# Node-chunk stages moved one turn behind the edge turns, with schedule and window bases read as one row per turn

A Trainium2 kernel in raw Bass, reviewed for correctness before it was run.

## The reference

~~~python
import numpy as np
import jax
import jax.numpy as jnp
def _softmax(x, axis=-1):
    return jax.nn.softmax(x, axis=axis)
def _gelu(x):
    return jax.nn.gelu(x, approximate=True)
def _silu(x):
    return jax.nn.silu(x)
def _sigmoid(x):
    return jax.nn.sigmoid(x)
def _layernorm(x, axis=-1, eps=1e-05):
    m = jnp.mean(x, axis=axis, keepdims=True)
    v = jnp.var(x, axis=axis, keepdims=True)
    return (x - m) / jnp.sqrt(v + eps)
def _scatter_add(tgt, idx, src, axis=0):
    return tgt.at[idx].add(src)
def _segment_sum(src, seg, n):
    return jax.ops.segment_sum(src, seg, n)
kernel_name = 'mk_gnn_ffn_d1_gnn_r8_d3c4bd'
def setup_inputs(seed: int=0):
    np.random.seed(seed)
    _w = jnp.asarray
    def _rec_inputs():
        import jax
        import jax.numpy as jnp
        _gk = jax.random.key(seed)
        x = -0.0002117 + 1 * jax.random.normal(jax.random.fold_in(_gk, 1), (6250, 256), jnp.float32)
        src = jax.random.randint(jax.random.fold_in(_gk, 2), (100000,), 0, 6250, jnp.int32)
        dst = jnp.minimum((6250 * jax.random.uniform(jax.random.fold_in(_gk, 3), (100000,)) ** 2.0).astype(jnp.int32), 49999)
        _o = jnp.argsort(dst, stable=True)
        src = src[_o]
        dst = dst[_o]
        edge_weight = jax.random.uniform(jax.random.fold_in(_gk, 12), (100000,), jnp.float32, 0.0, 1)
        return (x, src, dst, edge_weight)
    x, src, dst, edge_weight = _rec_inputs()
    def _L0_gnn_setup():
        import jax, jax.numpy as jnp
        import numpy as np
        N_NODES = 12500
        N_EDGES = 400000
        D_IN = 256
        D_OUT = 256
        key = jax.random.key(seed)
        k1, k2, k3, k4, k5 = jax.random.split(key, 5)
        inputs = jax.random.normal(k1, (N_NODES, D_IN), dtype=jnp.float32)
        init_range = np.sqrt(6.0 / (D_IN + D_OUT)).astype(np.float32)
        weight = jax.random.uniform(k2, (D_IN, D_OUT), dtype=jnp.float32, minval=-init_range, maxval=init_range)
        edge_src = jax.random.randint(k3, (N_EDGES,), 0, N_NODES, dtype=jnp.int32)
        edge_dst = jax.random.randint(k4, (N_EDGES,), 0, N_NODES, dtype=jnp.int32)
        edge_vals = jax.random.uniform(k5, (N_EDGES,), dtype=jnp.float32)
        return {'inputs': inputs, 'weight': weight, 'edge_src': edge_src, 'edge_dst': edge_dst, 'edge_vals': edge_vals}
    _L0_gnn_all = _L0_gnn_setup()
    _L0_gnn_in = {k: v for k, v in _L0_gnn_all.items() if k in ('weight',)}
    del _L0_gnn_all
    def _L0_ffn_setup():
        import math
        import jax, jax.numpy as jnp
        import numpy as np
        CAPACITY_FACTOR = 1.25
        TOP_K = 2
        LN_EPS = 1e-05
        def _layer_norm(x, gamma, beta):
            mu = jnp.mean(x, axis=-1, keepdims=True)
            var = jnp.var(x, axis=-1, keepdims=True)
            return (x - mu) * jax.lax.rsqrt(var + LN_EPS) * gamma + beta
        key = jax.random.key(seed)
        ks = jax.random.split(key, 4)
        B, S, D, F, E = (8, 512, 256, 512, 8)
        x = jax.random.normal(ks[0], (B, S, D), dtype=jnp.float32)
        Wr = jax.random.normal(ks[1], (D, E), dtype=jnp.float32) / np.sqrt(D)
        br = jnp.zeros((E,), jnp.float32)
        W1 = jax.random.normal(ks[2], (E, D, F), dtype=jnp.float32) / np.sqrt(D)
        b1 = jnp.zeros((E, F), jnp.float32)
        W2 = jax.random.normal(ks[3], (E, F, D), dtype=jnp.float32) / np.sqrt(F)
        b2 = jnp.zeros((E, D), jnp.float32)
        gamma = jnp.ones((D,), jnp.float32)
        beta = jnp.zeros((D,), jnp.float32)
        return {'x': x, 'Wr': Wr, 'br': br, 'W1': W1, 'b1': b1, 'W2': W2, 'b2': b2, 'gamma': gamma, 'beta': beta}
    _L0_ffn_all = _L0_ffn_setup()
    _L0_ffn_in = {k: v for k, v in _L0_ffn_all.items() if k in ('Wr', 'br', 'W1', 'b1', 'W2', 'b2', 'gamma', 'beta')}
    del _L0_ffn_all
    return {'x': x, 'src': src, 'dst': dst, 'edge_weight': edge_weight, 'L0_gnn_weight': _L0_gnn_in['weight'], 'L0_ffn_Wr': _L0_ffn_in['Wr'], 'L0_ffn_br': _L0_ffn_in['br'], 'L0_ffn_W1': _L0_ffn_in['W1'], 'L0_ffn_b1': _L0_ffn_in['b1'], 'L0_ffn_W2': _L0_ffn_in['W2'], 'L0_ffn_b2': _L0_ffn_in['b2'], 'L0_ffn_gamma': _L0_ffn_in['gamma'], 'L0_ffn_beta': _L0_ffn_in['beta']}
def reference(x, src, dst, edge_weight, L0_gnn_weight, L0_ffn_Wr, L0_ffn_br, L0_ffn_W1, L0_ffn_b1, L0_ffn_W2, L0_ffn_b2, L0_ffn_gamma, L0_ffn_beta):
    import jax
    import jax.numpy as jnp
    def _L0_gnn_ref(inputs, weight, edge_src, edge_dst, edge_vals):
        import jax, jax.numpy as jnp
        import numpy as np
        N_NODES = 12500
        N_EDGES = 400000
        D_IN = 256
        D_OUT = 256
        x = inputs @ weight
        msgs = edge_vals[:, None] * x[edge_src]
        out = jax.ops.segment_sum(msgs, edge_dst, num_segments=inputs.shape[0])
        return jax.nn.relu(out)
    def _L0_ffn_ref(x, Wr, br, W1, b1, W2, b2, gamma, beta):
        import math
        import jax, jax.numpy as jnp
        import numpy as np
        CAPACITY_FACTOR = 1.25
        TOP_K = 2
        LN_EPS = 1e-05
        def _layer_norm(x, gamma, beta):
            mu = jnp.mean(x, axis=-1, keepdims=True)
            var = jnp.var(x, axis=-1, keepdims=True)
            return (x - mu) * jax.lax.rsqrt(var + LN_EPS) * gamma + beta
        B, S, D = x.shape
        E = Wr.shape[1]
        N = B * S
        K = TOP_K
        logits = jnp.mean(x, axis=1) @ Wr + br
        routing_weights = jax.nn.softmax(logits, axis=-1)
        capacity = float(math.ceil(N * CAPACITY_FACTOR / E))
        expected_loads = routing_weights.sum(axis=0) * (N / B)
        scale = jnp.where(expected_loads > capacity, capacity / expected_loads, 1.0)
        routing_weights = jax.nn.softmax(routing_weights * scale, axis=-1)
        rw_tok = jnp.broadcast_to(routing_weights[:, None, :], (B, S, E)).reshape(N, E)
        top_w, top_i = jax.lax.top_k(rw_tok, K)
        top_w = jax.nn.softmax(top_w, axis=-1)
        xf = x.reshape(N, D)
        h = jax.nn.gelu(jnp.einsum('nd,edf->enf', xf, W1) + b1[:, None, :], approximate=False)
        y = jnp.einsum('enf,efd->end', h, W2) + b2[:, None, :]
        w_dense = jnp.zeros((N, E), x.dtype).at[jnp.arange(N)[:, None], top_i].add(top_w)
        out = jnp.einsum('ne,end->nd', w_dense, y).reshape(B, S, D)
        out = _layer_norm(out + x, gamma, beta)
        return out
    x = x + _L0_gnn_ref(_layernorm(x, axis=-1), L0_gnn_weight, src, dst, edge_weight)
    x = x + _L0_ffn_ref(_layernorm(x, axis=-1)[None], L0_ffn_Wr, L0_ffn_br, L0_ffn_W1, L0_ffn_b1, L0_ffn_W2, L0_ffn_b2, L0_ffn_gamma, L0_ffn_beta)[0]
    return x
_drawn_inputs = setup_inputs
def setup_inputs(seed=0):
    import zlib
    import numpy as np
    out = dict(_drawn_inputs(seed))
    spreads = {'L0_ffn_br': (0.0, 0.1),
     'L0_ffn_b1': (0.0, 0.523),
     'L0_ffn_b2': (0.0, 0.352),
     'L0_ffn_gamma': (1.0, 0.2),
     'L0_ffn_beta': (0.0, 0.1)}
    factors = {'L0_ffn_Wr': 8.0}
    for name, (base, spread) in spreads.items():
        noise = np.random.default_rng([zlib.crc32(name.encode()), seed]).standard_normal(out[name].shape)
        drawn = base * np.exp(spread * noise) if base else spread * noise
        out[name] = jnp.asarray(drawn.astype(out[name].dtype))
    for name, factor in factors.items():
        out[name] = (out[name] * factor).astype(out[name].dtype)
    return out
~~~

## The kernel before

This version passed the check below.

Parts that the change does not touch are left out, as marked.

~~~python
import concourse.bass as bass
from concourse import mybir
from contextlib import ExitStack
from functools import partial
F32 = mybir.dt.float32
F32R = mybir.dt.float32r
I32 = mybir.dt.int32
U32 = mybir.dt.uint32
ALU = mybir.AluOpType
ACT = mybir.ActivationFunctionType
AX = mybir.AxisListType
P = 128
NODES, D, EDGES = 6250, 256, 100000
FF, EXPERTS, TOPK = 512, 8, 2
KD = D // P
KF = FF // P
EPS = 1e-5
CAPACITY = float(-(-NODES * 5 // (4 * EXPERTS)))
GROUP, GROUPS, SETS = 2, 4, 4
BATCH = GROUP * GROUPS
TURN = 2 * BATCH
SLOTS = SETS * BATCH
AHEAD = SETS - 1
FULL = EDGES // P
LEFT = EDGES - FULL * P
TURNS = -(-(FULL + 1) // TURN)
TILES = TURNS * TURN
ROWCH = FULL // P
ROWREST = FULL - ROWCH * P
ROWTAIL = TILES - ROWCH * P
WIN = 64
WIDE = 512
WIDES = -(-NODES // WIDE)
COLS = WIDES * WIDE
CH = 2
CHW = CH * P
CHUNKS = -(-NODES // CHW)
NT = CHUNKS * CH
NFULL = NODES // P
NREST = NODES - NFULL * P
HT = TOPK * KF
PAIRS = HT // 2
def gnn_moe(nc, x, src, dst, edge_w, gnn_w, wr, br, w1, b1, w2, b2, gamma, beta, out):
    ctx = ExitStack()
    with ctx:
        def sb(name, shape, dt, stack=ctx):
            return stack.enter_context(nc.sbuf_tensor(name, shape, dt))
        def sem(name):
            return ctx.enter_context(nc.semaphore(name))
# ... lines 50 to 56 left out
        shift1 = sb("shift1", [P, NT], F32)
        gamma_bc = sb("gamma_bc", [P, D], F32)
        beta_bc = sb("beta_bc", [P, D], F32)
        wr_sb = sb("wr_sb", [P, KD, EXPERTS], F32)
        br_sb = sb("br_sb", [1, EXPERTS], F32)
        colsum = sb("colsum", [P, KD, CHUNKS], F32)
        plan = sb("plan", [1, 2, TURNS + 1], I32)
        planf = sb("planf", [1, 4, TURNS + 1], F32)
        back = sb("back", [1, TILES // GROUP], F32)
        misplaced = sb("misplaced", [1, 1], I32)
        route = sb("route", [1, 32, EXPERTS], F32)
        chosen = sb("chosen", [1, TOPK], I32)
        msum = sb("msum", [P, KD], F32)
        mixw = sb("mixw", [P, TOPK], F32)
# ... lines 71 to 121 left out
        ps = ctx.enter_context(nc.psum_tensor("ps", [P, 8, 512], F32))
# ... lines 123 to 135 left out
        var_ready, std_ready, scale_ready = sem("var_ready"), sem("std_ready"), sem("scale_ready")
        group_normed, onehot_ready = sem("group_normed"), sem("onehot_ready")
        batch_free, sums_free, group_summed = sem("batch_free"), sem("sums_free"), sem("group_summed")
        add_step = sem("add_step")
        scale_step = sem("scale_step")
        wide_hot, wide_hot_free, wide_summed, wide_free, wide_step = (
            sem(n) for n in ("wide_hot", "wide_hot_free", "wide_summed", "wide_free", "wide_step"))
        edges_done = sem("edges_done")
        staged, y_ready, x1_ready, nstep, nvar, nstd, xn_ready, xn_turned, xnT_ready = (
            sem(n) for n in ("staged", "y_ready", "x1_ready", "nstep", "nvar", "nstd", "xn_ready", "xn_turned", "xnT_ready"))
        turn_added = sem("turn_added")
        zero_ready, agg_zeroed = sem("zero_ready"), sem("agg_zeroed")
        msum_ready, logits_ready, exp_in, exp_out, experts_known, mix_spread = (
            sem(n) for n in ("msum_ready", "logits_ready", "exp_in", "exp_out", "experts_known", "mix_spread"))
        w1_in, w2_in, b_in, w1_split, w2_split, raw_used = (
            sem(n) for n in ("w1_in", "w2_in", "b_in", "w1_split", "w2_split", "raw_used"))
        b_ready = sem("b_ready")
        xsplit_h, xsplit, xsplit_free, l1_done, l1_free, gelu_done, gelu_free = (
            sem(n) for n in ("xsplit_h", "xsplit", "xsplit_free", "l1_done", "l1_free", "gelu_done", "gelu_free"))
        hsplit_h, hsplit, h_free, l2_done, l2_free = (
            sem(n) for n in ("hsplit_h", "hsplit", "h_free", "l2_done", "l2_free"))
        zstep, zvar, zrstd, zscale, zn_done, zpool, out_ready, z_free = (
            sem(n) for n in ("zstep", "zvar", "zrstd", "zscale", "zn_done", "zpool", "out_ready", "z_free"))
        stored = sem("stored")
        def hold(eng, name, s, value):
            eng.wait_ge(s, value)
            eng.sem_inc(turns[name], 1)
        def sum_slot(s, g):
            return ps[:, s, g * KD * WIN:(g + 1) * KD * WIN].rearrange("p (k m) -> p k m", k=KD)
        def planned(eng, u):
            c = eng.value_load(plan[0:1, 0, bass.ds(u, 1)], min_val=0, max_val=CHUNKS - 1)
            return c, eng.value_load(plan[0:1, 1, bass.ds(u, 1)], min_val=0, max_val=1)
        def turns_of(eng, turn):
            turn(0, 0)
            with eng.Fori(0, TURNS // 2) as i:
                turn(2 * i + 1, 2)
                turn(2 * i + 2, 0)
        block = ctx.enter_context(nc.Block())
        last_edges = slice(EDGES - P, EDGES)
        def edge_rows(a):
            return a[0:FULL * P].rearrange("(t e) -> t e", e=P)
        def load_tail(eng, raw, a, s):
            eng.dma_start(raw[ROWREST:ROWTAIL, ROWCH, :],
                          a[last_edges].rearrange("(o e) -> o e", o=1).to_broadcast([ROWTAIL - ROWREST, P])).then_inc(s, 16)
        @block.sync
        def _(sp):
# ... lines 182 to 195 left out
            sp.dma_start(x1[:, 0:NFULL, :], x[0:NFULL * P, :].rearrange("(n p) d -> p n d", p=P)).then_inc(x_in, 16)
            sp.dma_start(x1[0:NREST, NFULL, :], x[NFULL * P:NODES, :]).then_inc(x_in, 16)
            sp.wait_ge(experts_known, 1)
            ids = [sp.value_load(chosen[0:1, e:e + 1], min_val=0, max_val=EXPERTS - 1) for e in range(TOPK)]
            for e in range(TOPK):
                sp.dma_start(w1_raw[:, e, :, :],
                             w1[bass.ds(ids[e], 1), :, :].rearrange("o (k p) f -> p (o k) f", k=KD)).then_inc(w1_in, 16)
            for e in range(TOPK):
                sp.dma_start(b1_sb[:, e, :],
                             b1[bass.ds(ids[e], 1), :].rearrange("o (t p) -> p (o t)", p=P),
                             allow_slow_non_contiguous=True).then_inc(b_in, 16)
                sp.dma_start(b2_sb[:, e, :], b2[bass.ds(ids[e], 1), :].to_broadcast([P, D])).then_inc(b_in, 16)
            for e in range(TOPK):
                sp.dma_start(w2_raw[:, e, :, :],
                             w2[bass.ds(ids[e], 1), :, :].rearrange("o (t p) d -> p (o t) d", t=KF)).then_inc(w2_in, 16)
            def store(c, par):
                sp.wait_ge(out_ready, c + 1)
# ... lines 213 to 217 left out
            with sp.Fori(0, CHUNKS // 2) as i:
                store(2 * i, 0)
                store(2 * i + 1, 1)
            sp.wait_ge(out_ready, CHUNKS)
            sp.dma_start(out[NFULL * P:NODES, :], zn[0:NREST, 0, 0, :]).then_inc(stored, 16)
            sp.wait_ge(stored, 16 * CHUNKS)
        @block.gpsimd
        def _(pool):
            nc.gpsimd.memset(ident[:, :], 0.0).then_inc(pool_init, 1)
            pool.wait_ge(pool_init, 1)
            nc.gpsimd.affine_select(out=ident[:, :], in_=ident[:, :], compare_op=ALU.not_equal, fill=1.0, base=0,
                                    pattern=[[-1, P]], channel_multiplier=1).then_inc(ident_ready, 1)
            nc.gpsimd.iota(iota_i[:, :], [[1, WIDE]], base=0, channel_multiplier=0).then_inc(iota_ready, 1)
            nc.gpsimd.memset(aggT[:, :, COLS // 2:3 * COLS // 4], 0.0).then_inc(agg_zeroed, 1)
            def gather_turn(u, s0):
                for h in range(2):
                    hold(pool, "pool", ids_ready, 2 * u + h + 1)
                    for t in range((s0 + h) * BATCH, (s0 + h + 1) * BATCH):
                        nc.gpsimd.indirect_dma_start(
                            rows[:, t, :], None, x[:, :],
                            bass.IndirectOffsetOnAxis(ap=slot_id[:, t:t + 1], axis=0)).then_inc(gathered[t // GROUP], 16)
            turns_of(pool, gather_turn)
            pool.wait_ge(experts_known, 1)
            nc.gpsimd.memset(minus_half[:, :], -0.5).then_inc(pool_init, 1)
# ... lines 242 to 249 left out
            def finish(c, par):
# ... lines 251 to 257 left out
                nc.gpsimd.tensor_tensor(zn[:, par, :, :], zn[:, par, :, :],
                                        gamma_bc[:, :].unsqueeze(1).to_broadcast([P, CH, D]), ALU.mult).then_inc(zpool, 1)
                pool.wait_ge(zpool, c + 1)
                nc.gpsimd.tensor_tensor(zn[:, par, :, :], zn[:, par, :, :], zskip[:, par, :, :],
# ... lines 262 to 271 left out
        def _(act):
            act.wait_ge(zero_ready, 1)
            for k in range(KD):
                nc.scalar.copy(aggT[:, k, 0:COLS // 2], zero[:, 0:1].to_broadcast([P, COLS // 2])).then_inc(agg_zeroed, 1)
            act.wait_ge(src_ready, 1)
            for h in range(AHEAD):
                nc.scalar.copy(slot_id[:, h * BATCH:(h + 1) * BATCH],
                               src_id[:, h * BATCH:(h + 1) * BATCH]).then_inc(ids_ready, 1)
            nc.scalar.activation(warm[:, :], zero[:, :], ACT.Sqrt)
            act.wait_ge(setup_done, 1)
            def batch_std(n, s):
                act.wait_ge(var_ready, n + 1)
                nc.scalar.activation(small[:, s, 4, :], small[:, s, 3, :], ACT.Sqrt, bias=epsc[:, 0:1],
                                     scale=1.0 / D).then_inc(std_ready, 1)
            def norm_rows(n, s):
                act.wait_ge(scale_ready, n + 1)
                for t in range(s * BATCH, (s + 1) * BATCH):
                    i = nc.scalar.activation(rows[:, t, :], rows[:, t, :], ACT.Identity,
                                             bias=small[:, s, 7, t % BATCH:t % BATCH + 1],
                                             scale=small[:, s, 6, t % BATCH:t % BATCH + 1])
                    if t % GROUP == GROUP - 1:
                        i.then_inc(group_normed, 1)
                act.wait_ge(batch_free, n + SETS)
                act.sem_inc(turns["act"], 1)
                s = (s + AHEAD) % SETS
                nc.scalar.copy(slot_id[:, s * BATCH:(s + 1) * BATCH],
                               src_id[:, bass.ds(BATCH * (n + AHEAD), BATCH)]).then_inc(ids_ready, 1)
            def stage_chunk(c):
                nc.scalar.copy(stage[:, :, :], aggT[:, :, bass.ds(c * CHW, CHW)]).then_inc(staged, 1)
            def node_std(c):
                act.wait_ge(nvar, c + 1)
                nc.scalar.activation(nsmall[:, 4, :], nsmall[:, 3, :], ACT.Sqrt, bias=epsc[:, 0:1],
                                     scale=1.0 / D).then_inc(nstd, 1)
            def keep_turned(c):
                act.wait_ge(xn_turned, c + 1)
                for k in range(KD):
                    nc.scalar.activation(aggT[:, k, bass.ds(c * CHW, CHW)], ps[:, 5, k * CHW:(k + 1) * CHW],
                                         ACT.Identity, accum_out=colsum[:, k, bass.ds(c, 1)]).then_inc(xnT_ready, 1)
            def turn(u, s0):
                batch_std(2 * u, s0)
                norm_rows(2 * u, s0)
                c, take = planned(act, u)
                hold(act, "act", turn_added, u + 1)
                with act.If(take > 0):
                    stage_chunk(c)
                batch_std(2 * u + 1, s0 + 1)
                with act.If(take > 0):
                    node_std(c)
                norm_rows(2 * u + 1, s0 + 1)
                with act.If(take > 0):
                    keep_turned(c)
            turns_of(act, turn)
            act.wait_ge(edges_done, 1)
            left, _ = planned(act, TURNS)
            with act.Fori(0, CHUNKS) as c:
                with act.If(left <= c):
                    stage_chunk(c)
                    node_std(c)
                    keep_turned(c)
            for n, (o, i, b) in enumerate(((2, 1, 31), (8, 7, 30))):
                act.wait_ge(exp_in, n + 1)
                nc.scalar.activation(route[0:1, o, :], route[0:1, i, :], ACT.Exp,
                                     bias=route[0:1, b, 0:1]).then_inc(exp_out, 1)
            act.wait_ge(exp_in, 3)
            nc.scalar.activation(route[0:1, 22, 0:1], route[0:1, 21, 0:1], ACT.Exp).then_inc(exp_out, 1)
            act.wait_ge(b_in, 16 * 2 * TOPK)
            def gelu(c):
                for q in range(PAIRS):
                    act.wait_ge(l1_done, PAIRS * c + q + 1)
                    act.wait_ge(gelu_free, PAIRS * c + q + 1)
                    for s in range(2):
                        f = 2 * q + s
# ... lines 344 to 346 left out
            def norm(c, par):
                act.wait_ge(zscale, c + 1)
                act.wait_ge(z_free, c + 1)
                for j in range(CH):
                    i = nc.scalar.activation(zn[:, par, j, :], z[:, par, j, :], ACT.Identity,
# ... lines 352 to 360 left out
        def _(dve):
# ... lines 362 to 374 left out
            dve.wait_ge(src_turned, 1)
            nc.vector.tensor_copy(src_id[:, 0:TILES], psf[:, 0:TILES]).then_inc(src_ready, 1)
            dve.wait_ge(dst_in, 16 * 3)
            nc.vector.tensor_copy(dst_f[:, 0:ROWCH, :], dst_raw[:, 0:ROWCH, :])
            nc.vector.tensor_copy(dst_f[0:ROWTAIL, ROWCH, :], dst_raw[0:ROWTAIL, ROWCH, :]).then_inc(dst_float, 1)
            dve.wait_ge(dst_turned, 1)
            nc.vector.tensor_copy(dst_id[:, :], psf[:, 1024:1024 + TILES]).then_inc(dst_kept, 1)
            dve.wait_ge(iota_ready, 1)
            nc.vector.tensor_copy(iota[:, :], iota_i[:, :])
# ... lines 384 to 396 left out
            link(nc.vector.tensor_scalar(far[:, 2:3], far[:, 1:2], float(WIN - 1), far[:, 0:1], ALU.add, ALU.max))
            link(nc.vector.tensor_scalar(far[:, 2:3], far[:, 2:3], float(WIN - 1), None, ALU.is_gt))
            link(nc.vector.tensor_tensor(back[0:1, 0:TILES // GROUP - 1], base_f[0:1, 0:TILES // GROUP - 1],
                                         base_f[0:1, 1:TILES // GROUP], ALU.subtract))
            link(nc.vector.tensor_reduce(planf[0:1, 3, 0:1], back[0:1, 0:TILES // GROUP - 1], AX.X, ALU.max))
            link(nc.vector.tensor_scalar(planf[0:1, 3, 1:2], planf[0:1, 3, 0:1], 0.0, None, ALU.is_gt))
            nc.vector.tensor_tensor(far[0:1, 2:3], far[0:1, 2:3], planf[0:1, 3, 1:2], ALU.add).then_inc(far_ready, 1)
            starts = base_i[0:1, :].rearrange("p (t g) -> p t g", g=2 * GROUPS)[:, 0:TURNS - 1, 0]
            nc.vector.memset(plan[0:1, 0, 0:1], 0)
            link(nc.vector.tensor_single_scalar(plan[0:1, 0, 1:TURNS], starts, CHW.bit_length() - 1,
                                                ALU.logical_shift_right))
            link(nc.vector.tensor_copy(planf[0:1, 0, 0:TURNS], plan[0:1, 0, 0:TURNS]))
            link(nc.vector.tensor_tensor(planf[0:1, 0, 0:TURNS], planf[0:1, 0, 0:TURNS], iota[0:1, 0:TURNS], ALU.subtract))
            a, d = 0, 1
            while d < TURNS:
                nc.vector.tensor_copy(planf[0:1, 1 - a, 0:d], planf[0:1, a, 0:d])
                link(nc.vector.tensor_tensor(planf[0:1, 1 - a, d:TURNS], planf[0:1, a, d:TURNS],
                                             planf[0:1, a, 0:TURNS - d], ALU.min))
                a, d = 1 - a, 2 * d
            nc.vector.memset(planf[0:1, 2, 0:1], 0.0)
            link(nc.vector.scalar_tensor_tensor(planf[0:1, 2, 1:TURNS + 1], planf[0:1, a, 0:TURNS], 1.0, iota[0:1, 0:TURNS],
                                                ALU.min, ALU.add))
            nc.vector.memset(planf[0:1, 1, TURNS:TURNS + 1], 0.0)
            link(nc.vector.tensor_tensor(planf[0:1, 1, 0:TURNS], planf[0:1, 2, 1:TURNS + 1], planf[0:1, 2, 0:TURNS],
                                         ALU.subtract))
            dve.wait_ge(far_summed, 1)
            nc.vector.tensor_copy(misplaced[0:1, 0:1], psf[0:1, 3584:3585])
            link(nc.vector.tensor_single_scalar(planf[0:1, 3, 0:1], psf[0:1, 3584:3585], 0.0, ALU.is_equal))
            nc.vector.tensor_scalar(plan[0:1, 0, :], planf[0:1, 2, :], planf[0:1, 3, 0:1], None, ALU.mult)
            nc.vector.tensor_scalar(plan[0:1, 1, :], planf[0:1, 1, :], planf[0:1, 3, 0:1], None,
                                    ALU.mult).then_inc(path_known, 1)
            dve.wait_ge(path_known, 1)
            dve.sem_inc(setup_done, 1)
            nc.vector.memset(aggT[:, :, 3 * COLS // 4:COLS], 0.0).then_inc(agg_zeroed, 1)
            dve.wait_ge(agg_zeroed, 4)
            dve.sem_inc(turn_added, 1)
            LINKS = 4
            def row_stats(n, s, rnd):
                for t in range(BATCH):
                    if t % GROUP == 0:
                        dve.wait_ge(gathered[s * GROUPS + t // GROUP], 16 * GROUP * rnd)
                    i = nc.vector.bn_stats(stats[:, s, t, :], rows[:, s * BATCH + t, :])
                i.then_inc(step_dve, 1)
                dve.wait_ge(step_dve, LINKS * n + 1)
                st = stats[:, s, :, :]
                sm = small[:, s, :, :]
                nc.vector.tensor_tensor(sm[:, 1, :], st[:, :, 1], st[:, :, 4], ALU.subtract)
                nc.vector.tensor_tensor(sm[:, 0, :], st[:, :, 1], st[:, :, 4], ALU.add)
                nc.vector.tensor_tensor(sm[:, 2, :], st[:, :, 2], st[:, :, 5], ALU.add).then_inc(step_dve, 1)
                dve.wait_ge(step_dve, LINKS * n + 2)
                nc.vector.scalar_tensor_tensor(sm[:, 5, :], sm[:, 1, :], D / 4.0, sm[:, 1, :], ALU.mult,
                                               ALU.mult).then_inc(step_dve, 1)
                dve.wait_ge(step_dve, LINKS * n + 3)
                nc.vector.tensor_tensor(sm[:, 3, :], sm[:, 5, :], sm[:, 2, :], ALU.add).then_inc(var_ready, 1)
            def row_scale(n, s):
# ... lines 452 to 455 left out
                nc.vector.tensor_tensor(sm[:, 6, :], sm[:, 5, :], w_e[:, bass.ds(BATCH * n, BATCH)],
                                        ALU.mult).then_inc(scale_step, 1)
                dve.wait_ge(scale_step, n + 1)
                nc.vector.scalar_tensor_tensor(sm[:, 7, :], sm[:, 0, :], -0.5, sm[:, 6, :], ALU.mult,
                                               ALU.mult).then_inc(scale_ready, 1)
            def hot(n, s):
                dve.wait_ge(batch_free, n + 1)
                off = dst_off[:, bass.ds(BATCH * n, BATCH)]
                nc.vector.tensor_tensor(onehot[:, s * BATCH:(s + 1) * BATCH, :],
                                        iota[:, 0:WIN].unsqueeze(1).to_broadcast([P, BATCH, WIN]),
                                        off.unsqueeze(2).to_broadcast([P, BATCH, WIN]),
                                        ALU.is_equal).then_inc(onehot_ready, 1)
            def windows(n):
                return [dve.value_load(base_i[0:1, bass.ds(GROUPS * n + g, 1)], min_val=0, max_val=NODES - 1)
                        for g in range(GROUPS)]
            def add_sums(n, s, bases):
                hold(dve, "dve", group_summed, GROUPS * (n + 1))
                for g, base in enumerate(bases):
                    win = aggT[:, :, bass.ds(base, WIN)]
                    nc.vector.tensor_tensor(win, win, sum_slot(s, g), ALU.add).then_inc(add_step, 1)
                    (dve.wait_ge if g < GROUPS - 1 else partial(hold, dve, "dve"))(add_step, GROUPS * n + g + 1)
                dve.sem_inc(sums_free, 1)
            def node_tile(c, j):
                return x1[:, bass.ds(CH * c + j, 1), :].rearrange("p o d -> p (o d)")
            def node_stats(c):
                dve.wait_ge(x_in, 32)
                for j in range(CH):
                    if j == 0:
                        hold(dve, "dve", y_ready, c + 1)
                    nc.vector.scalar_tensor_tensor(node_tile(c, j), ps[:, 4, j * D:(j + 1) * D], 0.0, node_tile(c, j),
                                                   ALU.max, ALU.add).then_inc(x1_ready, 1)
                hold(dve, "dve", x1_ready, CH * (c + 1))
                for j in range(CH):
                    i = nc.vector.bn_stats(nstats[:, j, :], node_tile(c, j))
                i.then_inc(nstep, 1)
                dve.wait_ge(nstep, 5 * c + 1)
                nc.vector.tensor_tensor(nsmall[:, 0, :], nstats[:, :, 1], nstats[:, :, 4], ALU.add)
                nc.vector.tensor_tensor(nsmall[:, 2, :], nstats[:, :, 2], nstats[:, :, 5], ALU.add)
                nc.vector.tensor_tensor(nsmall[:, 1, :], nstats[:, :, 1], nstats[:, :, 4], ALU.subtract).then_inc(nstep, 1)
                dve.wait_ge(nstep, 5 * c + 2)
                nc.vector.scalar_tensor_tensor(nsmall[:, 5, :], nsmall[:, 1, :], D / 4.0, nsmall[:, 1, :], ALU.mult,
                                               ALU.mult).then_inc(nstep, 1)
                dve.wait_ge(nstep, 5 * c + 3)
                nc.vector.tensor_tensor(nsmall[:, 3, :], nsmall[:, 5, :], nsmall[:, 2, :], ALU.add).then_inc(nvar, 1)
            def node_norm(c):
                hold(dve, "dve", nstd, c + 1)
                nc.vector.reciprocal(rstd1[:, bass.ds(CH * c, CH)], nsmall[:, 4, :]).then_inc(nstep, 1)
                hold(dve, "dve", nstep, 5 * c + 4)
                nc.vector.scalar_tensor_tensor(shift1[:, bass.ds(CH * c, CH)], nsmall[:, 0, :], -0.5,
                                               rstd1[:, bass.ds(CH * c, CH)], ALU.mult, ALU.mult).then_inc(nstep, 1)
                hold(dve, "dve", nstep, 5 * c + 5)
                for j in range(CH):
                    i = nc.vector.tensor_scalar(xn[:, j, :], node_tile(c, j), rstd1[:, bass.ds(CH * c + j, 1)],
                                                shift1[:, bass.ds(CH * c + j, 1)], ALU.mult, ALU.add)
                i.then_inc(xn_ready, 1)
            def turn(u, s0, rnd, first=False):
                c, take = planned(dve, u)
                for h in range(2):
                    n, s = 2 * u + h, s0 + h
                    if not first:
                        bases = windows(n - 2)
                    row_stats(n, s, rnd)
                    hot(n, s)
                    if h == 1:
                        with dve.If(take > 0):
                            node_stats(c)
                    if not first:
                        add_sums(n - 2, (s + 2) % SETS, bases)
                    row_scale(n, s)
                    if h == 1:
                        with dve.If(take > 0):
                            node_norm(c)
                dve.sem_inc(turn_added, 1)
            path = dve.value_load(misplaced[0:1, 0:1], min_val=0, max_val=2 * P)
            with dve.If(path == 0):
                turn(0, 0, 1, True)
                with dve.Fori(0, TURNS // 2) as i:
                    turn(2 * i + 1, 2, i + 1)
                    turn(2 * i + 2, 0, i + 2)
                for h in range(2):
                    n = 2 * (TURNS - 1) + h
                    add_sums(n, h, windows(n))
            with dve.Else():
                dve.sem_inc(wide_free, 1)
                def wide_batch(n, s, rnd):
                    row_stats(n, s, rnd)
                    row_scale(n, s)
                    nc.vector.tensor_copy(dst_wide[:, :], dst_id[:, bass.ds(BATCH * n, BATCH)]).then_inc(wide_step, 1)
                    hold(dve, "dve", wide_step, n * (2 * WIDES + 1) + 1)
                    with dve.Fori(0, WIDES) as v:
                        for t in range(BATCH):
# ... lines 547 to 557 left out
                        dve.sem_inc(wide_free, 1)
                def wide_turn(u, s0, rnd):
                    wide_batch(2 * u, s0, rnd)
                    wide_batch(2 * u + 1, s0 + 1, rnd)
                    dve.sem_inc(turn_added, 1)
                wide_turn(0, 0, 1)
                with dve.Fori(0, TURNS // 2) as i:
                    wide_turn(2 * i + 1, 2, i + 1)
                    wide_turn(2 * i + 2, 0, i + 2)
            dve.sem_inc(edges_done, 1)
            left, _ = planned(dve, TURNS)
            with dve.Fori(0, CHUNKS) as c:
                with dve.If(left <= c):
                    node_stats(c)
                    node_norm(c)
            R = lambda k: route[0:1, k, :]
            S = lambda k: route[0:1, k, 0:1]
            dve.wait_ge(xnT_ready, KD * CHUNKS)
            nc.vector.tensor_reduce(msum[:, :], colsum[:, :, :], AX.X, ALU.add).then_inc(msum_ready, 1)
            dve.wait_ge(iota_ready, 1)
# ... lines 578 to 583 left out
            def softmax(n, logit, shift, ex, res):
                nc.vector.tensor_reduce(S(shift), R(logit), AX.X, ALU.max, negate=True).then_inc(exp_in, 1)
                dve.wait_ge(exp_out, n + 1)
                link(nc.vector.reduce_sum(S(29), R(ex), AX.X))
# ... lines 588 to 610 left out
            link(nc.vector.reciprocal(route[0:1, 24, 0:1], S(23)))
            nc.vector.tensor_tensor(route[0:1, 24, 1:2], S(22), route[0:1, 24, 0:1], ALU.mult).then_inc(mix_spread, 1)
            dve.wait_ge(mix_spread, 2)
            link(nc.vector.tensor_copy(mixw[:, :], ps[:, 7, 0:TOPK]))
# ... lines 615 to 641 left out
            ZL = 7
            def out_norm(c, par):
                sm = zsmall[:, par, :, :]
                for j in range(CH):
                    tile_ = x1[:, bass.ds(CH * c + j, 1), :].rearrange("p o d -> p (o d)")
                    nc.vector.scalar_tensor_tensor(z[:, par, j, :], tile_, rstd1[:, bass.ds(CH * c + j, 1)], b2mix[:, :],
                                                   ALU.mult, ALU.add).then_inc(zstep, 1)
                    dve.wait_ge(zstep, ZL * c + 2 * j + 1)
                    if j == 0:
# ... lines 651 to 663 left out
                nc.vector.scalar_tensor_tensor(sm[:, 3, :], sm[:, 1, :], D / 4.0, sm[:, 1, :], ALU.mult,
                                               ALU.mult).then_inc(zstep, 1)
                dve.wait_ge(zstep, ZL * c + 6)
                nc.vector.tensor_tensor(sm[:, 7, :], sm[:, 3, :], sm[:, 2, :], ALU.add).then_inc(zstep, 1)
                dve.wait_ge(zstep, ZL * c + 7)
                nc.vector.tensor_scalar(sm[:, 4, :], sm[:, 7, :], 1.0 / D, EPS, ALU.mult, ALU.add).then_inc(zvar, 1)
            def out_scale(c, par):
                sm = zsmall[:, par, :, :]
                dve.wait_ge(zrstd, c + 1)
                nc.vector.scalar_tensor_tensor(sm[:, 6, :], sm[:, 0, :], -0.5, sm[:, 5, :], ALU.mult,
                                               ALU.mult).then_inc(zscale, 1)
            split_h(0, 0)
            with dve.Fori(0, CHUNKS // 2) as i:
# ... lines 677 to 683 left out
        def _(pe):
            def turn(dst_col, chunks, done_sem):
                for c in range(ROWCH):
                    nc.tensor.transpose(psf[:, dst_col + c * P:dst_col + (c + 1) * P], chunks[:, c, :], ident[:, :])
# ... lines 688 to 697 left out
            nc.tensor.matmul(psf[:, 3072:3072 + TILES // GROUP], ones[0:1, :],
                             dst_id[0:1, :].rearrange("p (g t) -> p g t", t=GROUP)[:, :, 0],
                             start=True, stop=True).then_inc(base_spread, 1)
            pe.wait_ge(far_ready, 1)
            nc.tensor.matmul(psf[0:1, 3584:3585], far[:, 2:3], ones[:, 0:1], start=True, stop=True).then_inc(far_summed, 1)
            pe.wait_ge(path_known, 1)
            pe.wait_ge(setup_done, 1)
            pe.sem_inc(batch_free, SETS)
            path = pe.value_load(misplaced[0:1, 0:1], min_val=0, max_val=2 * P)
            def sum_batch(n, s):
                pe.wait_ge(onehot_ready, n + 1)
                for g in range(GROUPS):
                    pe.wait_ge(group_normed, GROUPS * n + g + 1)
                    sums = sum_slot(s, g)
                    for k in range(KD):
                        for t in range(GROUP):
                            slot = s * BATCH + g * GROUP + t
                            i = nc.tensor.matmul(sums[:, k, :], rows[:, slot, k * P:(k + 1) * P], onehot[:, slot, :],
                                                 start=(t == 0), stop=(t == GROUP - 1))
                    i.then_inc(group_summed, 1)
                hold(pe, "pe", group_summed, GROUPS * (n + 1))
                pe.sem_inc(batch_free, 1)
            def project(c):
                hold(pe, "pe", staged, c + 1)
                for j in range(CH):
                    for k in range(KD):
                        i = nc.tensor.matmul(ps[:, 4, j * D:(j + 1) * D], stage[:, k, j * P:(j + 1) * P],
                                             gnnw_sb[:, k, :], start=(k == 0), stop=(k == KD - 1))
                i.then_inc(y_ready, 1)
            def turn_xn(c):
                hold(pe, "pe", xn_ready, c + 1)
                for k in range(KD):
                    for j in range(CH):
                        i = nc.tensor.transpose(ps[:, 5, k * CHW + j * P:k * CHW + (j + 1) * P],
                                                xn[:, j, k * P:(k + 1) * P], ident[:, :])
                i.then_inc(xn_turned, 1)
            def turn(u, s0, first=False):
                c, take = planned(pe, u)
                for h in range(2):
                    if h == 1:
                        with pe.If(take > 0):
                            project(c)
                            turn_xn(c)
                    if not first:
                        pe.wait_ge(sums_free, 2 * u + h + 1 - SETS)
                    sum_batch(2 * u + h, s0 + h)
            pe.wait_ge(consts_in, 16 * 5)
            with pe.If(path == 0):
                turn(0, 0, True)
                turn(1, 2, True)
                turn(2, 0)
# ... lines 749 to 751 left out
            with pe.Else():
                pe.sem_inc(wide_hot_free, 2)
                def wide_batch(n, s):
                    hold(pe, "pe", group_normed, GROUPS * (n + 1))
                    with pe.Fori(0, WIDES) as v:
# ... lines 757 to 760 left out
                                i = nc.tensor.matmul(ps[:, k, :], rows[:, s * BATCH + t, k * P:(k + 1) * P],
                                                     onehot_wide[:, t % 2, :], start=(t == 0), stop=(t == BATCH - 1))
                            i.then_inc(wide_hot_free, 1)
                        pe.wait_ge(wide_hot_free, BATCH * (WIDES * n + v + 1) + 2)
                        pe.sem_inc(wide_summed, 1)
                    pe.sem_inc(batch_free, 1)
                def wide_turn(u, s0):
                    wide_batch(2 * u, s0)
                    wide_batch(2 * u + 1, s0 + 1)
                turns_of(pe, wide_turn)
            pe.wait_ge(edges_done, 1)
            left, _ = planned(pe, TURNS)
            with pe.Fori(0, CHUNKS) as c:
                with pe.If(left <= c):
                    project(c)
                    turn_xn(c)
            pe.wait_ge(msum_ready, 1)
            for k in range(KD):
                i = nc.tensor.matmul(ps[0:1, 6, 0:EXPERTS], msum[:, k:k + 1], wr_sb[:, k, :],
                                     start=(k == 0), stop=(k == KD - 1))
            i.then_inc(logits_ready, 1)
            pe.wait_ge(mix_spread, 1)
            nc.tensor.matmul(ps[:, 7, 0:TOPK], ones[0:1, :], route[0:1, 24, 0:TOPK], start=True, stop=True).then_inc(mix_spread, 1)
            pe.sem_inc(xsplit_free, 2)
            pe.sem_inc(h_free, 2)
            pe.wait_ge(w1_split, 1)
            def layer1(c, par, first=False):
                pe.wait_ge(xsplit, c + 1)
                for q in range(PAIRS):
# ... lines 790 to 825 left out
_INS = ["x", "src", "dst", "edge_weight", "L0_gnn_weight", "L0_ffn_Wr", "L0_ffn_br", "L0_ffn_W1", "L0_ffn_b1",
        "L0_ffn_W2", "L0_ffn_b2", "L0_ffn_gamma", "L0_ffn_beta"]
def kernel(**inputs):
# ... lines 829 to 834 left out
    for name in _INS:
        a = _np.ascontiguousarray(inputs[name])
        arrays[f"in_{name}"] = a
        args.append(nc.dram_tensor(f"in_{name}", a.shape, _mybir.dt.from_np(a.dtype), kind="ExternalInput").ap())
    result = nc.dram_tensor("out_0", (NODES, D), _mybir.dt.float32, kind="ExternalOutput").ap()
# ... lines 840 to 842 left out
~~~

## The change

The change takes the per-chunk node work off the critical path of an edge turn. A turn now stages and projects chunk `c` while statistics, normalisation, transpose and write-back run for the chunk that the previous turn projected. A new semaphore, `y_free`, guards the single projection bank, and the loop after the edges is skewed the same way. The schedule is laid out as one row per turn, and a new `plan_dve` row also carries the eight window bases, so each engine fetches all it needs with one multi-value load.

~~~diff
--- before.py
+++ after.py
@@ -59,9 +59,10 @@
         beta_bc = sb("beta_bc", [P, D], F32)
         wr_sb = sb("wr_sb", [P, KD, EXPERTS], F32)
         br_sb = sb("br_sb", [1, EXPERTS], F32)
         colsum = sb("colsum", [P, KD, CHUNKS], F32)
-        plan = sb("plan", [1, 2, TURNS + 1], I32)
+        plan = sb("plan", [1, TURNS + 1, 4], I32)
+        plan_dve = sb("plan_dve", [1, TURNS, 2 * GROUPS + 2], I32)
         planf = sb("planf", [1, 4, TURNS + 1], F32)
         back = sb("back", [1, TILES // GROUP], F32)
         misplaced = sb("misplaced", [1, 1], I32)
         route = sb("route", [1, 32, EXPERTS], F32)
@@ -140,10 +141,10 @@
         scale_step = sem("scale_step")
         wide_hot, wide_hot_free, wide_summed, wide_free, wide_step = (
             sem(n) for n in ("wide_hot", "wide_hot_free", "wide_summed", "wide_free", "wide_step"))
         edges_done = sem("edges_done")
-        staged, y_ready, x1_ready, nstep, nvar, nstd, xn_ready, xn_turned, xnT_ready = (
-            sem(n) for n in ("staged", "y_ready", "x1_ready", "nstep", "nvar", "nstd", "xn_ready", "xn_turned", "xnT_ready"))
+        y_free, staged, y_ready, x1_ready, nstep, nvar, nstd, xn_ready, xn_turned, xnT_ready = (
+            sem(n) for n in ("y_free", "staged", "y_ready", "x1_ready", "nstep", "nvar", "nstd", "xn_ready", "xn_turned", "xnT_ready"))
         turn_added = sem("turn_added")
         zero_ready, agg_zeroed = sem("zero_ready"), sem("agg_zeroed")
         msum_ready, logits_ready, exp_in, exp_out, experts_known, mix_spread = (
             sem(n) for n in ("msum_ready", "logits_ready", "exp_in", "exp_out", "experts_known", "mix_spread"))
@@ -161,13 +162,14 @@
             eng.wait_ge(s, value)
             eng.sem_inc(turns[name], 1)
         def sum_slot(s, g):
             return ps[:, s, g * KD * WIN:(g + 1) * KD * WIN].rearrange("p (k m) -> p k m", k=KD)
-        def planned(eng, u):
-            c = eng.value_load(plan[0:1, 0, bass.ds(u, 1)], min_val=0, max_val=CHUNKS - 1)
-            return c, eng.value_load(plan[0:1, 1, bass.ds(u, 1)], min_val=0, max_val=1)
+        def load_row(engine, row, most):
+            return nc.values_load_multi_w_load_instructions(row, engines=[engine], min_val=0, max_val=most)[1]
+        def planned(engine, u):
+            return load_row(engine, plan[0:1, bass.ds(u, 1), :].rearrange("p o n -> p (o n)"), CHUNKS - 1)
         def turns_of(eng, turn):
-            turn(0, 0)
+            turn(0, 0, True)
             with eng.Fori(0, TURNS // 2) as i:
                 turn(2 * i + 1, 2)
                 turn(2 * i + 2, 0)
         block = ctx.enter_context(nc.Block())
@@ -228,9 +230,9 @@
             nc.gpsimd.affine_select(out=ident[:, :], in_=ident[:, :], compare_op=ALU.not_equal, fill=1.0, base=0,
                                     pattern=[[-1, P]], channel_multiplier=1).then_inc(ident_ready, 1)
             nc.gpsimd.iota(iota_i[:, :], [[1, WIDE]], base=0, channel_multiplier=0).then_inc(iota_ready, 1)
             nc.gpsimd.memset(aggT[:, :, COLS // 2:3 * COLS // 4], 0.0).then_inc(agg_zeroed, 1)
-            def gather_turn(u, s0):
+            def gather_turn(u, s0, first=False):
                 for h in range(2):
                     hold(pool, "pool", ids_ready, 2 * u + h + 1)
                     for t in range((s0 + h) * BATCH, (s0 + h + 1) * BATCH):
                         nc.gpsimd.indirect_dma_start(
@@ -306,27 +308,31 @@
                 act.wait_ge(xn_turned, c + 1)
                 for k in range(KD):
                     nc.scalar.activation(aggT[:, k, bass.ds(c * CHW, CHW)], ps[:, 5, k * CHW:(k + 1) * CHW],
                                          ACT.Identity, accum_out=colsum[:, k, bass.ds(c, 1)]).then_inc(xnT_ready, 1)
-            def turn(u, s0):
+            def turn(u, s0, first=False):
                 batch_std(2 * u, s0)
                 norm_rows(2 * u, s0)
-                c, take = planned(act, u)
+                c, take, c_last, took = planned(mybir.EngineType.Activation, u)
                 hold(act, "act", turn_added, u + 1)
                 with act.If(take > 0):
                     stage_chunk(c)
+                if not first:
+                    with act.If(took > 0):
+                        node_std(c_last)
                 batch_std(2 * u + 1, s0 + 1)
-                with act.If(take > 0):
-                    node_std(c)
                 norm_rows(2 * u + 1, s0 + 1)
-                with act.If(take > 0):
-                    keep_turned(c)
+                if not first:
+                    with act.If(took > 0):
+                        keep_turned(c_last)
             turns_of(act, turn)
             act.wait_ge(edges_done, 1)
-            left, _ = planned(act, TURNS)
+            left, _, _, _ = planned(mybir.EngineType.Activation, TURNS)
+            stage_chunk(left)
             with act.Fori(0, CHUNKS) as c:
                 with act.If(left <= c):
-                    stage_chunk(c)
+                    hold(act, "act", y_ready, c + 1)
+                    stage_chunk(c + 1)
                     node_std(c)
                     keep_turned(c)
             for n, (o, i, b) in enumerate(((2, 1, 31), (8, 7, 30))):
                 act.wait_ge(exp_in, n + 1)
@@ -401,12 +407,12 @@
             link(nc.vector.tensor_reduce(planf[0:1, 3, 0:1], back[0:1, 0:TILES // GROUP - 1], AX.X, ALU.max))
             link(nc.vector.tensor_scalar(planf[0:1, 3, 1:2], planf[0:1, 3, 0:1], 0.0, None, ALU.is_gt))
             nc.vector.tensor_tensor(far[0:1, 2:3], far[0:1, 2:3], planf[0:1, 3, 1:2], ALU.add).then_inc(far_ready, 1)
             starts = base_i[0:1, :].rearrange("p (t g) -> p t g", g=2 * GROUPS)[:, 0:TURNS - 1, 0]
-            nc.vector.memset(plan[0:1, 0, 0:1], 0)
-            link(nc.vector.tensor_single_scalar(plan[0:1, 0, 1:TURNS], starts, CHW.bit_length() - 1,
+            nc.vector.memset(plan[0:1, 0, :], 0)
+            link(nc.vector.tensor_single_scalar(plan[0:1, 1:TURNS, 0], starts, CHW.bit_length() - 1,
                                                 ALU.logical_shift_right))
-            link(nc.vector.tensor_copy(planf[0:1, 0, 0:TURNS], plan[0:1, 0, 0:TURNS]))
+            link(nc.vector.tensor_copy(planf[0:1, 0, 0:TURNS], plan[0:1, 0:TURNS, 0]))
             link(nc.vector.tensor_tensor(planf[0:1, 0, 0:TURNS], planf[0:1, 0, 0:TURNS], iota[0:1, 0:TURNS], ALU.subtract))
             a, d = 0, 1
             while d < TURNS:
                 nc.vector.tensor_copy(planf[0:1, 1 - a, 0:d], planf[0:1, a, 0:d])
@@ -415,29 +421,39 @@
                 a, d = 1 - a, 2 * d
             nc.vector.memset(planf[0:1, 2, 0:1], 0.0)
             link(nc.vector.scalar_tensor_tensor(planf[0:1, 2, 1:TURNS + 1], planf[0:1, a, 0:TURNS], 1.0, iota[0:1, 0:TURNS],
                                                 ALU.min, ALU.add))
+            link(nc.vector.tensor_copy(planf[0:1, 2, TURNS:TURNS + 1], planf[0:1, 2, TURNS - 1:TURNS]))
             nc.vector.memset(planf[0:1, 1, TURNS:TURNS + 1], 0.0)
             link(nc.vector.tensor_tensor(planf[0:1, 1, 0:TURNS], planf[0:1, 2, 1:TURNS + 1], planf[0:1, 2, 0:TURNS],
                                          ALU.subtract))
             dve.wait_ge(far_summed, 1)
             nc.vector.tensor_copy(misplaced[0:1, 0:1], psf[0:1, 3584:3585])
             link(nc.vector.tensor_single_scalar(planf[0:1, 3, 0:1], psf[0:1, 3584:3585], 0.0, ALU.is_equal))
-            nc.vector.tensor_scalar(plan[0:1, 0, :], planf[0:1, 2, :], planf[0:1, 3, 0:1], None, ALU.mult)
-            nc.vector.tensor_scalar(plan[0:1, 1, :], planf[0:1, 1, :], planf[0:1, 3, 0:1], None,
-                                    ALU.mult).then_inc(path_known, 1)
+            for col, row in ((0, 2), (1, 1)):
+                nc.vector.tensor_scalar(plan[0:1, :, col], planf[0:1, row, :], planf[0:1, 3, 0:1], None, ALU.mult)
+                nc.vector.tensor_scalar(plan[0:1, 1:TURNS + 1, 2 + col], planf[0:1, row, 0:TURNS], planf[0:1, 3, 0:1],
+                                        None, ALU.mult)
+                nc.vector.tensor_scalar(plan_dve[0:1, 1:TURNS, 2 * GROUPS + col], planf[0:1, row, 0:TURNS - 1],
+                                        planf[0:1, 3, 0:1], None, ALU.mult)
+            nc.vector.tensor_copy(plan_dve[0:1, 1:TURNS, 0:2 * GROUPS],
+                                  base_i[0:1, 0:(TURNS - 1) * 2 * GROUPS].rearrange("p (t g) -> p t g", g=2 * GROUPS)).then_inc(path_known, 1)
             dve.wait_ge(path_known, 1)
             dve.sem_inc(setup_done, 1)
             nc.vector.memset(aggT[:, :, 3 * COLS // 4:COLS], 0.0).then_inc(agg_zeroed, 1)
             dve.wait_ge(agg_zeroed, 4)
             dve.sem_inc(turn_added, 1)
             LINKS = 4
             def row_stats(n, s, rnd):
+                row_sums(n, s, rnd)
+                row_var(n, s)
+            def row_sums(n, s, rnd):
                 for t in range(BATCH):
                     if t % GROUP == 0:
                         dve.wait_ge(gathered[s * GROUPS + t // GROUP], 16 * GROUP * rnd)
                     i = nc.vector.bn_stats(stats[:, s, t, :], rows[:, s * BATCH + t, :])
                 i.then_inc(step_dve, 1)
+            def row_var(n, s):
                 dve.wait_ge(step_dve, LINKS * n + 1)
                 st = stats[:, s, :, :]
                 sm = small[:, s, :, :]
                 nc.vector.tensor_tensor(sm[:, 1, :], st[:, :, 1], st[:, :, 4], ALU.subtract)
@@ -464,11 +480,8 @@
                 nc.vector.tensor_tensor(onehot[:, s * BATCH:(s + 1) * BATCH, :],
                                         iota[:, 0:WIN].unsqueeze(1).to_broadcast([P, BATCH, WIN]),
                                         off.unsqueeze(2).to_broadcast([P, BATCH, WIN]),
                                         ALU.is_equal).then_inc(onehot_ready, 1)
-            def windows(n):
-                return [dve.value_load(base_i[0:1, bass.ds(GROUPS * n + g, 1)], min_val=0, max_val=NODES - 1)
-                        for g in range(GROUPS)]
             def add_sums(n, s, bases):
                 hold(dve, "dve", group_summed, GROUPS * (n + 1))
                 for g, base in enumerate(bases):
                     win = aggT[:, :, bass.ds(base, WIN)]
@@ -484,8 +497,9 @@
                         hold(dve, "dve", y_ready, c + 1)
                     nc.vector.scalar_tensor_tensor(node_tile(c, j), ps[:, 4, j * D:(j + 1) * D], 0.0, node_tile(c, j),
                                                    ALU.max, ALU.add).then_inc(x1_ready, 1)
                 hold(dve, "dve", x1_ready, CH * (c + 1))
+                dve.sem_inc(y_free, 1)
                 for j in range(CH):
                     i = nc.vector.bn_stats(nstats[:, j, :], node_tile(c, j))
                 i.then_inc(nstep, 1)
                 dve.wait_ge(nstep, 5 * c + 1)
@@ -508,34 +522,37 @@
                     i = nc.vector.tensor_scalar(xn[:, j, :], node_tile(c, j), rstd1[:, bass.ds(CH * c + j, 1)],
                                                 shift1[:, bass.ds(CH * c + j, 1)], ALU.mult, ALU.add)
                 i.then_inc(xn_ready, 1)
             def turn(u, s0, rnd, first=False):
-                c, take = planned(dve, u)
                 for h in range(2):
                     n, s = 2 * u + h, s0 + h
+                    row_sums(n, s, rnd)
+                    if h == 0 and not first:
+                        *bases, c_last, took = load_row(
+                            mybir.EngineType.DVE, plan_dve[0:1, bass.ds(u, 1), :].rearrange("p o n -> p (o n)"), NODES - 1)
+                        c_last = nc.s_assert_within(c_last, 0, CHUNKS - 1)
+                    row_var(n, s)
+                    hot(n, s)
+                    if h == 1 and not first:
+                        with dve.If(took > 0):
+                            node_norm(c_last)
                     if not first:
-                        bases = windows(n - 2)
-                    row_stats(n, s, rnd)
-                    hot(n, s)
-                    if h == 1:
-                        with dve.If(take > 0):
-                            node_stats(c)
-                    if not first:
-                        add_sums(n - 2, (s + 2) % SETS, bases)
+                        add_sums(n - 2, (s + 2) % SETS, bases[h * GROUPS:(h + 1) * GROUPS])
                     row_scale(n, s)
-                    if h == 1:
-                        with dve.If(take > 0):
-                            node_norm(c)
+                    if h == 0 and not first:
+                        with dve.If(took > 0):
+                            node_stats(c_last)
                 dve.sem_inc(turn_added, 1)
+            dve.sem_inc(y_free, 1)
             path = dve.value_load(misplaced[0:1, 0:1], min_val=0, max_val=2 * P)
             with dve.If(path == 0):
                 turn(0, 0, 1, True)
                 with dve.Fori(0, TURNS // 2) as i:
                     turn(2 * i + 1, 2, i + 1)
                     turn(2 * i + 2, 0, i + 2)
+                bases = load_row(mybir.EngineType.DVE, base_i[0:1, TILES // GROUP - 2 * GROUPS:TILES // GROUP], NODES - 1)
                 for h in range(2):
-                    n = 2 * (TURNS - 1) + h
-                    add_sums(n, h, windows(n))
+                    add_sums(2 * (TURNS - 1) + h, h, bases[h * GROUPS:(h + 1) * GROUPS])
             with dve.Else():
                 dve.sem_inc(wide_free, 1)
                 def wide_batch(n, s, rnd):
                     row_stats(n, s, rnd)
@@ -564,9 +581,9 @@
                 with dve.Fori(0, TURNS // 2) as i:
                     wide_turn(2 * i + 1, 2, i + 1)
                     wide_turn(2 * i + 2, 0, i + 2)
             dve.sem_inc(edges_done, 1)
-            left, _ = planned(dve, TURNS)
+            left, _, _, _ = planned(mybir.EngineType.DVE, TURNS)
             with dve.Fori(0, CHUNKS) as c:
                 with dve.If(left <= c):
                     node_stats(c)
                     node_norm(c)
@@ -717,8 +734,9 @@
                     i.then_inc(group_summed, 1)
                 hold(pe, "pe", group_summed, GROUPS * (n + 1))
                 pe.sem_inc(batch_free, 1)
             def project(c):
+                pe.wait_ge(y_free, c + 1)
                 hold(pe, "pe", staged, c + 1)
                 for j in range(CH):
                     for k in range(KD):
                         i = nc.tensor.matmul(ps[:, 4, j * D:(j + 1) * D], stage[:, k, j * P:(j + 1) * P],
@@ -730,15 +748,19 @@
                     for j in range(CH):
                         i = nc.tensor.transpose(ps[:, 5, k * CHW + j * P:k * CHW + (j + 1) * P],
                                                 xn[:, j, k * P:(k + 1) * P], ident[:, :])
                 i.then_inc(xn_turned, 1)
+            def u_is_later(u):
+                return not (isinstance(u, int) and u == 0)
             def turn(u, s0, first=False):
-                c, take = planned(pe, u)
+                c, take, c_last, took = planned(mybir.EngineType.PE, u)
                 for h in range(2):
                     if h == 1:
                         with pe.If(take > 0):
                             project(c)
-                            turn_xn(c)
+                        if u_is_later(u):
+                            with pe.If(took > 0):
+                                turn_xn(c_last)
                     if not first:
                         pe.wait_ge(sums_free, 2 * u + h + 1 - SETS)
                     sum_batch(2 * u + h, s0 + h)
             pe.wait_ge(consts_in, 16 * 5)
@@ -763,17 +785,18 @@
                             i.then_inc(wide_hot_free, 1)
                         pe.wait_ge(wide_hot_free, BATCH * (WIDES * n + v + 1) + 2)
                         pe.sem_inc(wide_summed, 1)
                     pe.sem_inc(batch_free, 1)
-                def wide_turn(u, s0):
+                def wide_turn(u, s0, first=False):
                     wide_batch(2 * u, s0)
                     wide_batch(2 * u + 1, s0 + 1)
                 turns_of(pe, wide_turn)
             pe.wait_ge(edges_done, 1)
-            left, _ = planned(pe, TURNS)
+            left, _, _, _ = planned(mybir.EngineType.PE, TURNS)
+            project(left)
             with pe.Fori(0, CHUNKS) as c:
                 with pe.If(left <= c):
-                    project(c)
+                    project(c + 1)
                     turn_xn(c)
             pe.wait_ge(msum_ready, 1)
             for k in range(KD):
                 i = nc.tensor.matmul(ps[0:1, 6, 0:EXPERTS], msum[:, k:k + 1], wr_sb[:, k, :],
~~~

## The check

The check is the build for the chip, then a run in the instruction-level simulator with its race detector on. The run must end, and the outputs must be finite and agree with the reference within bounds. The ways it can end:

A. it passes
B. a data race: two accesses to the same memory (SBUF, PSUM or DRAM) that nothing orders, a PSUM bank conflict among them
C. a semaphore race: a wait that different increments can meet, or an increment or clear that is not ordered with a wait and can change what the wait sees
D. deadlock or hang: instructions wait on each other for ever, whether the build finds the cycle, the simulator stops, or the run times out
E. NaN or inf turns up in an output or on the way
F. wrong values: finite, but they differ from the reference by more than the check allows
G. a read of memory that was never written or still holds another tile's data, or an access out of bounds
H. the build refuses the kernel: no space, an operand or instruction that the hardware rules do not allow, or a check of the builder such as low-precision accumulation
I. the chip stops the program with an error

## The review, before the run

Sizes: TURNS = 49, TILES = 784, CHUNKS = 25, CHW = 256, COLS = 6656, SETS = 4.

**`stage`, one buffer.** ACT writes it in `stage_chunk`; PE reads it in `project`. The next `stage_chunk` now comes before `node_std(c_last)`, so the old chain through `nvar` no longer protects it.
- In turn u, `norm_rows(2 * u, s0)` runs first and waits `batch_free` ≥ 2u + 4. PE starts that semaphore at 4, so this means `sum_batch(2u - 1)` has finished.
- That call follows turn u-1's `project` in PE order, so the read is over.
- In the last loop, `hold(act, "act", y_ready, c + 1)` gives the same order. Closed.

**PSUM bank 4.** PE writes it in `project(c)`; DVE reads it in `node_stats(c)`.
- `dve.sem_inc(y_free, 1)` follows the hold on `x1_ready`, so the reads are complete.
- With the initial increment, `pe.wait_ge(y_free, c + 1)` means `node_stats(0..c-1)` are done. DVE alone increments it, and cannot pass c + 1 before `project(c)`.
- The transposes of `turn_xn` use bank 5 and window sums use banks 0 to 3.

**`xn`, `nsmall` and bank 5.** `node_norm(c + 1)` waits for `node_std(c + 1)`. On ACT that comes after `keep_turned(c)`, which waited for `turn_xn(c)`. This holds in the turns and in the last loop.

**Deadlock.** In turn u:
- DVE `node_stats(c_last)` needs turn u-1's `project`.
- ACT `node_std(c_last)` needs that `node_stats`, and comes before `batch_std(2u + 1)`.
- DVE `node_norm(c_last)` needs `node_std`.
- PE `project(c)` needs `node_stats(c_last)` and ACT's staging; PE `turn_xn(c_last)` needs `node_norm`.
- `add_sums(2u - 2)` and `add_sums(2u - 1)` need only PE work of turn u-1.

No cycle. `turn_added` still cannot reach u + 2 before ACT's wait for u + 1, because `row_scale(2u + 1)` needs the later `batch_std`.

**End of the edges.** Copying `planf` row 2 from TURNS-1 to TURNS forces take = 0 in turn 48. The chunk taken in turn 47 finishes in turn 48 and nothing stays pending. `left` equals the chunks done and is at most 24.

**The extra chunk.** At c = 24, ACT stages chunk 25, columns 6400 to 6655. These fit COLS exactly. They are zeroed at setup, and windows reach at most column 6312.
- `project(25)` needs `y_free` ≥ 26 and `staged` ≥ 26; both reach 26.
- Nobody reads its result. Later PE matmuls follow in order, and the logits that gate the expert loads come after it.
- `xnT_ready` still totals 50.

**Schedule tables.** `plan` row 0 is fully zeroed; rows 1 to 49 get all four columns. `plan_dve` row 0 is unwritten but never read, since `first` skips the load. Rows 1 to 48 are full, and u reaches 48.
- Row u holds `base_i[8(u-1) + 4h + g]`, exactly the old `windows(n - 2)`. The final load covers bases 384 to 391.
- `took` and `c_last` are shifted by one row in both tables.
- The last write signals `path_known`; DVE waits on it before `setup_done`, which ACT and PE wait for.
- The new copy into `planf` is linked on both sides; the Trainium skill's "VectorE: DVE Perf Modes" says that the DRAIN does not make a same-engine read-after-write safe.

**First turns.** ACT and DVE skip last-turn work at u = 0. PE uses `u_is_later`, because its turn 1 also carries `first=True`. Take at turn 0 is zero, so turn 1 agrees on all three engines.

**Wide path.** The plan is multiplied by zero, so take, took and `left` are zero. `y_free` already holds 1, so `project(0)` can start. `wide_turn` and `gather_turn` accept the extra argument.

**`step_dve` order.** Splitting `row_stats` keeps the increments in the same order.

**Numerics.** The arithmetic per chunk and per window is unchanged.

**Least trust.** The builder side: `values_load_multi_w_load_instructions` with ten values and a dynamic row. Register counts look level on DVE (20 loaded values in the loop body before and after) and double on PE. SBUF grows by about 2.4 KB per partition, and the full allocation is not shown.

Chances: A 0.78, B 0.05, C 0.03, D 0.04, E 0.01, F 0.03, G 0.02, H 0.03, I 0.01.

Forecast: A

## The result

The version passed the check.

## Why

The run passed, and the printed code explains it at each risky place.

**Bank 4.** `project(c)` in turn u comes before `turn_xn(c_last)` and `sum_batch(2u+1)`. PE reaches it once `sum_batch(2u)` is done, which needs `row_scale(2u)` on DVE. DVE issues `node_stats(c_last)` right after that `row_scale`, so nothing in this chain puts the bank 4 reads before the new matmuls. The new pair does: `dve.sem_inc(y_free, 1)` after the hold on `x1_ready`, and `pe.wait_ge(y_free, c + 1)`. One increment before the edge path plus one per chunk gives c + 1 exactly when chunks 0 to c-1 have been read. Without the wait, PE could overwrite a bank that DVE was still reading (not run).

**`stage`.** In a turn, `act.wait_ge(batch_free, n + SETS)` in `norm_rows(2u)` means `sum_batch(2u-1)` is over, and so is turn u-1's `project`, which precedes it on PE. In the last loop, `hold(act, "act", y_ready, c + 1)` matters on the first executed trip, when `project(left)` may still be reading `stage`. On later trips `keep_turned(c - 1)` has already waited for a transpose that follows `project(c)` on PE.

**`xn` and bank 5.** `node_norm(c + 1)` waits for `node_std(c + 1)`, which ACT issues after `keep_turned(c)`. That call waited for `xn_turned`.

**`aggT`.** A chunk taken in turn u lies below the first window of turn u-1. ACT's hold on `turn_added` at u + 1 means all batches of the turns before u-1 have been added. The windows of turn u-1 and later start no lower than that first window on this path, so neither `stage_chunk(c)` nor the delayed `keep_turned(c_last)` meets them.

**The last turn.** Copying `planf` row 2 from TURNS-1 to TURNS makes take zero in turn 48, which has no successor. Without it, a chunk projected in turn 48 would never reach `node_stats`. After the edges PE waits in `project(left)` for `y_free` at left + 1, which would stand at left. DVE's next `node_stats(left)`, which raises it, would wait for `y_ready` from that same `project`: a hang. Taking the drawn `dst` as 6250·q² at quantile q, the take in turn 48 would have been 1, so the line probably matters on these inputs (estimate, not run).

**The tail.** On the executed trips PE projects chunks up to 25, columns 6400 to 6655, which end exactly at COLS = 6656. Both `staged` and `y_free` reach 26.

**The tables.** Row u of `plan_dve` starts at base 8(u-1), as `windows(n - 2)` did. Row 0 is never loaded.

**Not settled.** Only one of the two edge paths runs for a given input, and the result does not say which. The other path's semaphore counts are then checked by reading alone. No run with a part left out is shown, so the needed lines are known by argument. Users of bank 4 in the omitted lines were not seen.

## On a chip

The pass covers one set of inputs and the simulator's timing; no chip run is shown. The Trainium skill's "PSUM — Partial Sum Buffer" says that two engines on one bank and quadrant at once raise an error and can return wrong data instead of stalling. Banks 4 and 5 therefore rest on the quoted semaphore waits under real engine timing too.

## The review in hindsight

The forecast was right. What decided it was treating each single buffer separately after the skew and finding an order for each: `batch_free` and `y_ready` for `stage`, `y_free` for bank 4, and `keep_turned` before the next `node_std` for `xn`. Reading the `planf` copy as the line that leaves nothing pending after turn 48 closed the likeliest hang.

There are two real gaps. The delayed `keep_turned(c_last)` writes `aggT` while DVE adds windows to the same tensor. The review never says why the columns are disjoint; the schedule's bound by the first window of the previous turn shows it.

"Take at turn 0 is zero" is also stated without its reason. The memset puts 0 in row 0, so the running minimum at index 0 is 0 and `planf` row 2 is 0 at index 1.

Its least-trusted place, the builder's acceptance of the multi-value loads, caused no trouble.

## What to carry to other kernels

When a stage is moved one trip later, list every tensor and PSUM bank it shares with the stage left behind, the single-buffered ones first, since the old wait chain may no longer run through the right instruction. Then check the two ends: the first trip must skip the delayed half unless its chunk was projected before the loop, and the last must leave nothing projected whose result is needed and that no later code finishes. Count a new "free" semaphore from its initial increment to the final extra trip, and check that the extra trip's index still fits the buffer.
